# A change to a kernel

A Trainium2 kernel in raw Bass. Each change is traced through the code before it is run; then its result is given, and at the end why.

## The inputs

From the reference program:

~~~python
kernel_name = 'mk_xattn_ffn_d2_seqx_r4_080c63'
~~~

The reference program's inputs, by name, type and shape:

~~~text
x: float32 [16, 128, 512]
ctx_2048: float32 [16, 128, 512]
mask_BxS2_bk0: bool [16, 128]
mask_Bx1xSxS_fk0: float32 [16, 1, 128, 128]
L0_ffn_w_gate: float32 [2048, 512]
L0_ffn_w_up: float32 [2048, 512]
L0_ffn_w_down: float32 [512, 2048]
L1_xattn_Wq: float32 [512, 512]
L1_xattn_Wk: float32 [512, 512]
L1_xattn_Wv: float32 [512, 512]
L1_xattn_Wo: float32 [512, 512]
L1_xattn_gate: float32 [1, 32, 1, 1]
L1_ffn_gate_w: float32 [12, 512]
L1_ffn_w1: float32 [12, 64, 512]
L1_ffn_w2: float32 [12, 512, 64]
L1_ffn_w3: float32 [12, 64, 512]
~~~

## The kernel

This version passes the check below. Parts that the changes do not touch are left out, as marked.

~~~python
from contextlib import ExitStack
import numpy as np
import concourse.bass as bass
from concourse import mybir
ALU = mybir.AluOpType
ACT = mybir.ActivationFunctionType
F32 = mybir.dt.float32
F16 = mybir.dt.float16
BF16 = mybir.dt.bfloat16
U8 = mybir.dt.uint8
AX = mybir.AxisListType.X
P = 128
B = 16
D = 512
KT = D // P
F = 2048
FC = F // 512
FT = F // P
WN = 4
WCH = D * F // P // WN
H = 32
HD = D // H
NG = 16
E = 12
EF = 64
EH = E * EF
HALF = EH // 2
ET = EH // P
TOPK = 2
CAP = int(np.ceil(B * P / E * 1.25))
# ... lines 31 to 44 stand in the diff
        return t[:, bass.ds(self.at(1), 1)]
def wait(eng, sem, value):
    if not (isinstance(value, int) and value <= 0):
# ... lines 48 to 54 stand in the diff
        step(at, sum(t >= s for s in stages)) if stages else step(at)
    pairs = (B - lag - 1) // 2
    last = lag + 1 + 2 * pairs
    for t in range(lag + 1):
# ... lines 59 to 64 stand in the diff
    for t in range(last, B + lag):
        staged(t, static(t))
class Link:
    def __init__(self, eng, sem, per=0):
        self.eng, self.sem, self.per, self.n, self.b = eng, sem, per, 0, None
    def start(self, b):
        assert self.n in (0, self.per), (self.sem, self.n)
        self.b, self.n = b, 0
    def __call__(self, ins):
        self.n += 1
        ins.then_inc(self.sem, 1)
        self.eng.wait_ge(self.sem, self.n if self.b is None else self.b.at(self.per, self.n))
def bc(ap, shape):
    return ap.broadcast_to(shape)
def build(nc, x_in, ctx_in, ctxT_in, mmask_in, amaskT, wg_in, wu_in, wd_in, wq_in, wk_in, wv_in, wo_in,
          hgate_in, gw_in, w1_in, w3_in, w2_in, rope_in, out):
    with ExitStack() as ctx:
        def sb(name, shape, dt=F32, at=ctx):
            return at.enter_context(nc.sbuf_tensor(name, shape, dt))
        used_sems = []
        def sem(name):
            used_sems.append(nc.alloc_semaphore(name=name))
            return used_sems[-1]
        bank = [ctx.enter_context(nc.psum_tensor(f"bank{i}", [P, 512], F32)) for i in range(8)]
# ... lines 89 to 91 left out
        ident_f = sb("ident_f", [P, P])
        ident_h = sb("ident_h", [P, P], F16)
        ident_b = sb("ident_b", [P, P], BF16)
        stats = sb("stats", [P, B, 6])
        mean = sb("mean", [P, B])
        var = sb("var", [P, B])
        rstd = sb("rstd", [P, B])
# ... lines 99 to 103 left out
        def finish_stats(eng, link):
            link(eng.tensor_tensor(t16[0][:], stats[:, :, 1], stats[:, :, 4], ALU.add))
            link(eng.tensor_scalar(mean[:], t16[0][:], 0.5, None, ALU.mult))
            link(eng.tensor_tensor(t16[1][:], stats[:, :, 1], stats[:, :, 4], ALU.subtract))
            link(eng.tensor_tensor(t16[2][:], t16[1][:], t16[1][:], ALU.mult))
            link(eng.tensor_tensor(t16[0][:], stats[:, :, 2], stats[:, :, 5], ALU.add))
            link(eng.tensor_scalar(t16[0][:], t16[0][:], 1.0 / D, None, ALU.mult))
            link(eng.scalar_tensor_tensor(var[:], t16[2][:], 0.25, t16[0][:], ALU.mult, ALU.add))
            return eng.tensor_scalar(vare[:], var[:], LN_EPS, None, ALU.add)
        attn_w = sb("attn_w", [P, 4, 2, KT, D], F16)
        wmean = sb("wmean", [P, 3])
        tern_at = ExitStack()
        tern = [sb(n, [P, KT, F], BF16, tern_at) for n in ("wg_t", "wu_t")] + [sb("wd_t", [P, FT, D], BF16, tern_at)]
# ... lines 117 to 127 left out
        with ExitStack() as part:
# ... lines 129 to 169 left out
            block = part.enter_context(nc.Block())
            @block.sync
            def _(sp):
                sp.dma_start(mask_words[:],
                             mmask_in.rearrange("b m -> (b m)").partition_broadcast(P)).then_inc(mask_loaded, 16)
                def step(at):
                    if b := at(0):
                        settle(sp, root_set)
                        wait(sp, p1_stats, b.at(1, -1))
                        n = bass.ds(b.at(1), 1)
                        sp.dma_start(b.of(x), x_in[n, :, :].rearrange("a p d -> (a p) d")).then_inc(x_loaded[b.p], 16)
                        settle(sp, root_set)
                        wait(sp, p1_scores, b.at(1, -1))
                        sp.dma_start(ctxT[b.p][:], ctxT_in[n, :, :].rearrange("a (k p) m -> p (a k) m", p=P))\
                            .then_inc(ctxT_loaded[b.p], 16)
                    if b := at(1):
                        settle(sp, root_set)
                        wait(sp, p1_read, b.at(1, -1))
                        sp.dma_start(ctxn[b.p][:], ctx_in[bass.ds(b.at(1), 1), :, :].rearrange("a p d -> (a p) d"))\
                            .then_inc(ctxn_loaded[b.p], 16)
                run_steps(sp, 1, step)
            @block.scalar
            def _(act):
                def step(at, stage):
# ... lines 194 to 204 left out
                    if b := at(2):
                        act.wait_ge(p1_prT, b.at(1, 1))
                        wait(act, p1_read, b.at(1, -1))
                        nc.scalar.activation(prT[b.p][:], bank[4 + b.p][:, 0:P], ACT.Copy).then_inc(p1_prTs, 1)
# ... lines 209 to 212 left out
                    if (b := at(0)) and stage:
# ... lines 214 to 217 left out
                        nc.scalar.activation(scrap, raw[m][:, bass.ds(b.at(WCH, -WCH * WN * stage), WCH)], ACT.Abs,
                                             accum_out=wsum[:, m, bass.ds(n, 1)]).then_inc(w_abs, 1)
# ... lines 220 to 227 left out
            def _(pool):
                nc.gpsimd.memset(root[:], -0.5).then_inc(root_set, 1)
                nc.gpsimd.memset(ones, 1.0).then_inc(w_ones, 1)
                pool.wait_ge(root_set, 1)
                for n, t in enumerate((ident_f, ident_h, ident_b)):
                    nc.gpsimd.memset(t[:], 0.0).then_inc(ident_zero, 1)
                    pool.wait_ge(ident_zero, n + 1)
                    nc.gpsimd.affine_select(out=t[:], in_=t[:], compare_op=ALU.not_equal, fill=1.0, base=0,
                                            pattern=[[-1, P]], channel_multiplier=1).then_inc(ident_ready, 1)
                def step(at):
                    if b := at(0):
                        pool.wait_ge(p1_stats, b.at(1, 1))
                        wait(pool, p1_xn, b.at(1, -1))
                        nc.gpsimd.tensor_tensor(rs[b.p][:], ve[b.p][:], root[:, 0:1], ALU.pow)\
                            .then_inc(p1_rstd, 1)
                run_steps(pool, 0, step)
            @block.vector
            def _(dve):
# ... lines 246 to 250 left out
                def step(at):
                    if b := at(2):
# ... lines 253 to 257 left out
                        nc.vector.tensor_reduce(nmx[b.p][:], sm[b.p][:], AX, ALU.max, negate=True).then_inc(p1_max, 1)
                    if b := at(1):
                        dve.wait_ge(p1_rstd, b.at(1, 1))
                        wait(dve, p1_xT, b.at(1, -1))
                        nc.vector.tensor_scalar(xn[b.p][:], b.of(x), mv[b.p][:, 0:1], rs[b.p][:, 0:1],
                                                ALU.subtract, ALU.mult).then_inc(p1_xn, 1)
# ... lines 264 to 306 left out
            def _(pe):
                pe.wait_ge(ident_ready, 3)
                pe.wait_ge(w_ones, 1)
                def step(at):
                    if b := at(1):
                        pe.wait_ge(p1_xn, b.at(1, 1))
                        wait(pe, p1_xTs, b.at(1, -1))
                        for k in range(KT):
                            ins = nc.tensor.transpose(bank[b.p][:, k * P:(k + 1) * P], xn[b.p][:, k * P:(k + 1) * P],
# ... lines 316 to 321 left out
                    if b := at(1):
# ... lines 323 to 325 left out
                        for k in range(KT):
                            ins = nc.tensor.matmul(bank[2 + b.p][:, 0:P], xnT[b.p][:, k, :], ctxT[b.p][:, k, :],
# ... lines 328 to 340 left out
        with ExitStack() as part:
# ... lines 342 to 394 left out
            BT, BG, BU, BH, BD = 0, (1, 2), (3, 4), (5, 6), 7
            @block.sync
            def _(sp):
                for m, w in enumerate((wq_in, wk_in, wv_in, wo_in)):
                    if m >= 2:
                        sp.wait_ge(aw_split, m - 1)
                    sp.dma_start(aw[m % 2][:].rearrange("p (k n) -> p k n", k=KT),
                                 w.rearrange("(k p) n -> p k n", p=P)).then_inc(aw_loaded[m % 2], 16)
# ... lines 403 to 420 left out
                def step(at):
                    if b := at(0):
                        rms(b)
                        if b.i is None and b.off < 4:
                            split(b.off)
# ... lines 426 to 499 left out
                def hidden(b, c):
                    s = slice(c * 512, (c + 1) * 512)
                    dve.wait_ge(silu_done, b.at(FC, c + 1))
                    dve.wait_ge(up_done, b.at(FC, c + 1))
                    nc.vector.tensor_tensor(h[b.p][:, s], sg[c % 2][:], bank[BU[c % 2]][:], ALU.mult)\
                        .then_inc(h_done, 1)
                    dve.wait_ge(h_done, b.at(FC, c + 1))
                    nc.vector.tensor_reduce(am4[b.p][:, c:c + 1], h[b.p][:, s], AX, ALU.max,
                                            apply_absolute_value=True).then_inc(amax_done, 1)
# ... lines 509 to 598 left out
                def step(at):
                    if b := at(1):
                        gate_up(b)
                    if b := at(0):
                        transpose_x(b)
                    if b := at(3):
                        down(b)
                    if b := at(2):
                        transpose_h(b)
                run_steps(pe, 3, step)
        tern_at.close()
        moe_raw = sb("moe_raw", [P, 3, KT * EH])
        with ExitStack() as part:
# ... lines 612 to 646 left out
            BS, BP, BO, BGEN = (0, 1), (2, 3), (4, 5), (6, 7)
# ... lines 648 to 653 left out
                def step(at):
                    if b := at(0):
                        settle(sp, vaug_set)
                        wait(sp, ctx_split, b.at(1, -1))
                        n = bass.ds(b.at(1), 1)
                        sp.dma_start(ctxf[b.p][:], ctxT_in[n, :, :].rearrange("a (k p) m -> p (a k) m", p=P))\
                            .then_inc(s_in[b.p], 16)
                        settle(sp, vaug_set)
                        wait(sp, s_free, b.at(8, -8))
                        sp.dma_start(amask[b.p][:], amaskT[n, :, :].rearrange("a q k -> (a q) k"))\
                            .then_inc(s_in[b.p], 16)
                        if b.i is None and b.off == 1:
                            for j, (w, kt) in enumerate(((w1_in, KT), (w3_in, KT), (w2_in, ET))):
                                sp.dma_start(moe_raw[:, j, :].rearrange("p (k n) -> p k n", k=kt),
                                             w.rearrange("(k p) n -> p k n", p=P)).then_inc(moe_loaded, 16)
                run_steps(sp, 1, step)
            @block.gpsimd
            def _(pool):
# ... lines 672 to 698 left out
                def subtract(b, n):
# ... lines 700 to 703 left out
                def step(at):
                    b0, b1 = at(0), at(1)
                    if b0:
                        split_ctx(b0)
                        lr.start(b0)
                    for n in range(10):
                        if b1 and n < 8:
                            subtract(b1, n)
                        if b0 and 4 <= n < 7:
                            rotate(b0, 0, n - 4, q_out, (q_hi, q_lo), q_rot)
                        if b0 and n >= 7:
                            rotate(b0, 1, n - 7, k_out, (k_hi, k_lo), k_rot)
                run_steps(pool, 2, step)
            @block.scalar
            def _(act):
# ... lines 719 to 746 left out
                def high(b, j, src, arrived, turned, done):
                    act.wait_ge(arrived, b.at(1, 1))
                    wait(act, turned, b.at(2))
                    dst = stack[j][:, :, 0:2, :] if j == 0 else stack[j][:, :, 0:4:2, :]
# ... lines 751 to 801 left out
            def _(dve):
# ... lines 803 to 818 left out
                def adapter_max(b, n):
# ... lines 820 to 825 left out
                    nc.vector.tensor_tensor(sm4[i][:], s, bc(mx4[i][:].rearrange("p (h a) -> p h a", a=1), [P, 4, P]),
                                            ALU.subtract).then_inc(sub_dve, 1)
                def norm(b, c):
# ... lines 829 to 834 left out
                    if c < 2:
                        wait(dve, otr_done, b.at(1))
                        nc.vector.tensor_tensor(o[:, hs, :], g[:, :, 0:HD], rzb, ALU.mult).then_inc(norm_done, 1)
                    else:
                        ln(nc.vector.tensor_tensor(rz16[:], rz16[:], tg[:, hs], ALU.mult))
                        ln(nc.vector.tensor_tensor(oad[:], g[:, :, 0:HD], rzb, ALU.mult))
                        nc.vector.tensor_tensor(o[:, hs, :], o[:, hs, :], oad[:], ALU.add).then_inc(norm_done, 1)
                def low(b, j, src, hi, turned, done):
                    dve.wait_ge(hi, b.at(1, 1))
# ... lines 844 to 846 left out
                    nc.vector.tensor_tensor(bot, bc(src.rearrange("p h (a d) -> p h a d", a=1), [P, H, 2, HD]), top,
                                            ALU.subtract).then_inc(done, 1)
                def copy_stack(b, j, turned):
                    dve.wait_ge(turned, b.at(2, 2))
                    wait(dve, s_done, b.at(NG, -NG))
                    nc.vector.tensor_copy(stT[b.p][j][:, 8:16, :].rearrange("p k t -> p (k t)"),
                                          bank16(BGEN[1], F16)).then_inc(st_dve, 1)
                def step(at):
# ... lines 855 to 857 left out
                    for n in range(NG):
                        if n == 0 and b0:
                            wait(dve, xT_done, b0.at(1))
                            nc.vector.tensor_scalar(lnx[:], b0.of(x), b0.col(mean), b0.col(rstd),
                                                    ALU.subtract, ALU.mult).then_inc(ln_done, 1)
# ... lines 863 to 884 left out
                        if n == 11 and b2:
                            dve.wait_ge(wo_done, b2.at(1, 1))
                            nc.vector.tensor_tensor(b2.of(x), bank[BGEN[0]][:], b2.of(x), ALU.add).then_inc(p3_x, 1)
                        if 12 <= n < 15 and b0:
                            copy_stack(b0, n - 12, (tq_done, tk_done, ta_done)[n - 12])
                        if n == 15 and b2:
                            dve.wait_ge(p3_x, b2.at(1, 1))
                            nc.vector.bn_stats(b2.of(stats), b2.of(x)).then_inc(p3_done, 1)
                run_steps(dve, 2, step)
            @block.tensor
            def _(pe):
                pe.wait_ge(vaug_set, 8)
                def project(g, parts, m, done):
                    hi, lo = parts
                    whi, wlo = attn_w[:, m, 0], attn_w[:, m, 1]
                    for k in range(KT):
                        nc.tensor.matmul(bank[g][:], hi[:, k, :], whi[:, k, :], start=(k == 0), stop=False)
                        nc.tensor.matmul(bank[g][:], hi[:, k, :], wlo[:, k, :], start=False, stop=False)
                        ins = nc.tensor.matmul(bank[g][:], lo[:, k, :], whi[:, k, :], start=False, stop=(k == KT - 1))
                    ins.then_inc(done, 1)
                def scores(b, n):
                    u, e = n % 8 // 2, n % 2
                    rows = slice(64 * e, 64 * e + 64)
# ... lines 908 to 916 left out
                    for j in range(4):
                        ins = nc.tensor.matmul(bank[BS[e]][:, j * P:(j + 1) * P], stT[b.p][0][rows, 4 * u + j, :],
                                               stT[b.p][1 if n < 8 else 2][rows, 4 * u + j, :], start=True, stop=True)
                    ins.then_inc(s_done, 1)
                def turn_probs(b, n):
                    pe.wait_ge(exp_done, b.at(NG, n + 1))
                    wait(pe, t_out, b.at(NG, n - 1))
                    for j in range(4):
                        ins = nc.tensor.transpose(bank[BP[n % 2]][:, j * P:(j + 1) * P], sm4[n % 4][:, j, :], ident_f[:])
                    ins.then_inc(t_done, 1)
                def read_values(b, n):
# ... lines 928 to 934 left out
                    for j in range(4):
                        ins = nc.tensor.matmul(bank[BO[c % 2]][32 * j:32 * j + 32, g * P:(g + 1) * P],
                                               vaug[b.p][n // 8][:, 4 * (n % 8) + j, :], pT[n % 2][:, j, :],
                                               start=True, stop=True)
                    ins.then_inc(pv_done, 1)
                def turn_back(b, c, g):
                    pe.wait_ge(o_out, b.at(4, c + 1))
                    for i in range(4):
                        ins = nc.tensor.transpose(bank[g][:, i * P:(i + 1) * P], oT[:, c, i * P:(i + 1) * P], ident_f[:])
                    ins.then_inc(bt_done, 1)
                def turn_stack(b, j, hi, lo, turned):
                    pe.wait_ge(hi, b.at(1, 1))
                    pe.wait_ge(lo, b.at(1, 1))
                    flat = stack[j][:].rearrange("p h s d -> p (h s d)")
                    for half in range(2):
                        if j == 0 and half:
                            pe.wait_ge(av_out, b.at(1, 1))
                        for k in range(8):
                            ins = nc.tensor.transpose(bank16(BGEN[half], F16)[:, k * P:(k + 1) * P],
                                                      flat[:, (8 * half + k) * P:(8 * half + k + 1) * P], ident_h[:])
                        ins.then_inc(turned, 1)
                def general(at, n):
                    b0, b1, b2 = at(0), at(1), at(2)
                    g0, g1 = BGEN
                    if n == 1 and b0:
                        pe.wait_ge(ln_done, b0.at(1, 1))
                        wait(pe, st_dve, b0.at(3))
                        for k in range(KT):
                            ins = nc.tensor.transpose(bank[g1][:, k * P:(k + 1) * P], lnx[:, k * P:(k + 1) * P], ident_f[:])
                        ins.then_inc(xT_done, 1)
# ... lines 965 to 986 left out
                    if n == 8 and b2:
                        pe.wait_ge(norm_done, b2.at(4, 4))
                        for k in range(KT):
                            ins = nc.tensor.transpose(bank[g0][:, k * P:(k + 1) * P],
                                                      o[:].rearrange("p h d -> p (h d)")[:, k * P:(k + 1) * P], ident_f[:])
                        ins.then_inc(otr_done, 1)
# ... lines 993 to 1007 left out
                        pe.wait_ge(st_dve, b0.at(3, 1))
                        turn_stack(b0, 1, k_hi, k_lo, tk_done)
                    if n == 14 and b0:
                        pe.wait_ge(st_act, b0.at(3, 2))
                        pe.wait_ge(st_dve, b0.at(3, 2))
                        turn_stack(b0, 2, ak_hi, ak_lo, ta_done)
                def step(at):
                    for n in range(NG):
                        if b := at(1):
                            scores(b, n)
                        general(at, n)
                        b, m = group(at, n, 2)
                        if b:
                            turn_probs(b, m)
                        b, m = group(at, n, 3)
                        if b:
                            read_values(b, m)
                run_steps(pe, 2, step)
        used_sems.remove(moe_loaded)
# ... lines 1027 to 1083 stand in the diff
                finish_stats(nc.vector, link).then_inc(p4_var, 1)
                dve.wait_ge(gw_loaded, 16)
# ... lines 1086 to 1167 stand in the diff
            block = part.enter_context(nc.Block())
# ... lines 1169 to 1198 stand in the diff
                        wait(act, y_done, b.at(1, -1))
                        hi = hTp[b.p][0][:].rearrange("p k t -> p (k t)")
                        nc.scalar.activation(hi[:, 0:CUT], bank[2 * b.p][:], ACT.Copy)
                        nc.scalar.activation(hi[:, CUT:EH], bank[2 * b.p + 1][:, 0:EH - CUT], ACT.Copy).then_inc(h_hi, 1)
# ... lines 1203 to 1268 stand in the diff
                        wait(pe, h_lo, b.at(1, -1))
                        for k in range(ET):
                            dst = bank[2 * b.p + k // 4][:, (k % 4) * P:(k % 4 + 1) * P]
                            ins = nc.tensor.transpose(dst, hw[b.p][:, k * P:(k + 1) * P], ident_f[:])
# ... lines 1273 to 1279 stand in the diff
                            nc.tensor.matmul(bank[4 + b.p][:], hi[:, k, :], w2p[:, 0, k, :], start=(k == 0), stop=False)
                            nc.tensor.matmul(bank[4 + b.p][:], hi[:, k, :], w2p[:, 1, k, :], start=False, stop=False)
                            ins = nc.tensor.matmul(bank[4 + b.p][:], lo[:, k, :], w2p[:, 0, k, :], start=False,
                                                   stop=(k == ET - 1))
                        ins.then_inc(y_done, 1)
                run_steps(pe, 1, step)
def rope_tables():
    inv = 1.0 / 10000.0 ** (np.arange(0, HD, 2, dtype=np.float32) / HD)
    freqs = np.outer(np.arange(P, dtype=np.float32), inv)
    emb = np.concatenate([freqs, freqs], -1)
    cos, sin = np.cos(emb), np.sin(emb)
    sin[:, :HD // 2] *= -1
    scale = np.float32(HD ** -0.5)
    iota = np.broadcast_to(np.arange(E), (P, E))
    return np.concatenate([cos * scale, sin * scale, cos, sin, iota], -1).astype(np.float32)
def stack_order():
    order = np.empty(H, np.int64)
    for head in range(H):
        n, j = divmod(head, 4)
        order[2 * (4 * (n // 2) + j) + n % 2] = head
    return (order[:, None] * HD + np.arange(HD)).ravel()
def kernel(**inputs):
# ... lines 1302 to 1305 left out
    arrays = {
# ... lines 1307 to 1320 left out
        "w1": a["L1_ffn_w1"].reshape(EH, D).T,
        "w3": a["L1_ffn_w3"].reshape(EH, D).T,
        "w2": a["L1_ffn_w2"].transpose(0, 2, 1).reshape(EH, D),
# ... lines 1324 to 1333 left out
~~~

## The check

Each version is built for the chip and then run in the instruction-level simulator with its race detector on. The run must end, and the outputs must be finite and agree with the reference within bounds. A version can fail by a data race, a semaphore race, a deadlock, NaN or inf, wrong values, a read of memory that it has not written, or a refusal by the build. The simulator fills memory that was never written with NaN and refuses most reads of bytes that still belong to an earlier tile.

## Change 1, to the kernel above

~~~diff
--- before.py
+++ after.py
@@ -31,14 +31,16 @@
 MAGIC = 1.5 * 2.0 ** 23
 LN_EPS, RMS_EPS, Q_EPS = 1e-5, 1e-6, 1e-5
 class Batch:
-    def __init__(self, i, off):
-        self.i, self.off, self.p = i, off, off % 2
+    def __init__(self, i, off, stride=2):
+        self.i, self.off, self.p, self.stride = i, off, off % 2, stride
     def at(self, per, more=0):
         n = per * self.off + more
-        return n if self.i is None else self.i * (2 * per) + n
+        return n if self.i is None else self.i * (self.stride * per) + n
     def turn(self, per, more=0):
         n = per * (self.off // 2) + more
-        return n if self.i is None else self.i * per + n
+        return n if self.i is None else self.i * (self.stride // 2 * per) + n
+    def pair(self):
+        return [Batch(self.i, 2 * self.off + v, 2 * self.stride) for v in range(2)]
     def of(self, t):
         return t[:, bass.ds(self.at(1), 1), :].rearrange("p a n -> p (a n)")
     def col(self, t):
@@ -48,7 +50,7 @@
         eng.wait_ge(sem, value)
 def settle(eng, sem):
     eng.wait_ge(sem, 1)
-def run_steps(eng, lag, step, stages=()):
+def run_steps(eng, lag, step, stages=(), between=None):
     def static(t):
         return lambda k: Batch(None, t - k) if 0 <= t - k < B else None
     def staged(t, at):
@@ -59,6 +61,8 @@
         staged(t, static(t))
     starts = [lag + 1] + [s for s in stages if lag + 1 < s < last]
     for first, end in zip(starts, starts[1:] + [last]):
+        if between and first in stages:
+            between(stages.index(first) + 1)
         with eng.Fori(0, (end - first) // 2) as i:
             for u in range(2):
                 staged(first, lambda k, u=u: Batch(i, first + u - k))
@@ -1027,57 +1031,99 @@
         nc.clear_and_free_semaphores(used_sems)
         used_sems = [moe_loaded]
         nc.all_engine_barrier()
+        xT4 = attn_w[:].rearrange("p m s k n -> p (m s k n)").rearrange("p (b j c) -> p b j c", b=B, j=2)
         w2p = sb("w2p", [P, 2, ET, D], F16)
         hid = sb("hid", [P, B, EH])
-        logits = sb("logits", [P, B, E])
-        moe_link = sem("moe_link")
+        wt = sb("wt", [P, B, E])
+        w2_split = sem("w2_split")
         with ExitStack() as part:
             w13 = sb("w13", [P, 2, 2, KT, EH], F16, part)
             gwf = sb("gwf", [P, KT, E], F32, part)
             gwp = sb("gwp", [P, 2, KT, E], F16, part)
             l4x = [sb(f"l4x{i}", [P, D], F32, part) for i in range(2)]
-            xT4 = [[sb(f"xT4_{i}_{j}", [P, KT, P], F16, part) for j in range(2)] for i in range(2)]
             za = [sb(f"za{i}", [P, HALF], F32, part) for i in range(2)]
             z = [sb(f"z{i}", [P, EH], F32, part) for i in range(2)]
+            def r3(name):
+                return sb(name, [P, B, E], F32, part)
+            logits, eq, lg2 = r3("logits"), r3("eq"), r3("lg2")
+            iota = sb("iota", [P, E], F32, part)
+            oh = sb("oh", [P, TOPK, B, E], F32, part)
+            ohb = sb("ohb", [P, TOPK, B, E], BF16, part)
+            COUNTS = TOPK * B * E
+            pos = moe_raw[:, 0, 0:COUNTS].rearrange("p (s e) -> p s e", e=E)
+            tot, cum = (moe_raw[:, 0, n * COUNTS:(n + 1) * COUNTS].rearrange("p (e s) -> p e s", e=E) for n in (1, 2))
+            cand = moe_raw[:, 0, 3 * COUNTS:3 * COUNTS + B * E].rearrange("p (b e) -> p b e", e=E)
+            m = [sb(f"m{i}", [P, B], F32, part) for i in range(4)]
+            rw = [sb(f"rw{i}", [P, B], F32, part) for i in range(3)]
+            tri = sb("tri", [P, P], BF16, part)
+            one = sb("one", [P, P], BF16, part)
+            segs = sb("segs", [P, E, TOPK * B], F32, part)
             gw_loaded, w_high, w_low, p4_link, p4_var, p4_rstd, gw_high, gw_split = (
                 sem(n) for n in ("gw_loaded", "w_high", "w_low", "p4_link", "p4_var", "p4_rstd", "gw_high", "gw_split"))
             p4_xn, p4_xT, p4_hi, p4_lo, lg_done, lg_out, a_done, b_done, a_out, z_done, hid_done = (
                 sem(n) for n in ("p4_xn", "p4_xT", "p4_hi", "p4_lo", "lg_done", "lg_out", "a_done", "b_done",
                                  "a_out", "z_done", "hid_done"))
+            iota_loaded, tri_zero, tri_ready, segs_zero, segs_ready, rt_link, rt_diff, rt_exp, rt_oh, rt_tot = (
+                sem(n) for n in ("iota_loaded", "tri_zero", "tri_ready", "segs_zero", "segs_ready", "rt_link", "rt_diff",
+                                 "rt_exp", "rt_oh", "rt_tot"))
             block = part.enter_context(nc.Block())
+            STAGES = (B // 2, B // 2 + 2, B // 2 + 4, B // 2 + 6)
+            BLG, BA, BB, BTRI, BONE = (2, 7), (3, 4), (5, 6), 0, 7
             def w_part(j, hl):
                 t = w13[:, j, hl] if j < 2 else w2p[:, hl]
                 return t.rearrange("p k n -> p (k n)")
+            def rows(b, j):
+                return xT4[:, bass.ds(b.at(1), 1), j, :].rearrange("p a n -> p (a n)")
             @block.sync
             def _(sp):
                 sp.dma_start(gwf[:], gw_in.rearrange("(k p) e -> p k e", p=P)).then_inc(gw_loaded, 16)
+                sp.dma_start(iota[:], rope_in[:, 4 * HD:4 * HD + E]).then_inc(iota_loaded, 16)
             @block.gpsimd
             def _(pool):
+                pool.wait_ge(moe_loaded, 48)
+                nc.gpsimd.tensor_copy(w_part(1, 0), moe_raw[:, 1, :]).then_inc(w_high, 1)
                 pool.wait_ge(p4_var, 1)
                 nc.gpsimd.tensor_tensor(rstd[:], vare[:], root[:], ALU.pow).then_inc(p4_rstd, 1)
-                pool.wait_ge(moe_loaded, 48)
-                nc.gpsimd.tensor_copy(w_part(2, 0), moe_raw[:, 2, :]).then_inc(moe_link, 1)
-                pool.wait_ge(moe_link, 1)
-                nc.gpsimd.tensor_tensor(w_part(2, 1), moe_raw[:, 2, :], w_part(2, 0), ALU.subtract).then_inc(moe_link, 1)
+                nc.gpsimd.memset(one[:], 1.0).then_inc(tri_zero, 1)
+                nc.gpsimd.memset(tri[:], 1.0).then_inc(tri_zero, 1)
+                pool.wait_ge(tri_zero, 2)
+                nc.gpsimd.affine_select(out=tri[:], in_=tri[:], compare_op=ALU.is_gt, fill=0.0, base=0,
+                                        pattern=[[1, P]], channel_multiplier=-1).then_inc(tri_ready, 1)
+                nc.gpsimd.memset(segs[:], 1.0).then_inc(segs_zero, 1)
+                pool.wait_ge(segs_zero, 1)
+                nc.gpsimd.memset(segs[:, :, 0:1], 0.0).then_inc(segs_ready, 1)
+                nc.gpsimd.tensor_copy(w_part(2, 0), moe_raw[:, 2, :]).then_inc(w2_split, 1)
+                pool.wait_ge(w2_split, 1)
+                nc.gpsimd.tensor_tensor(w_part(2, 1), moe_raw[:, 2, :], w_part(2, 0), ALU.subtract).then_inc(w2_split, 1)
             @block.scalar
             def _(act):
                 act.wait_ge(moe_loaded, 48)
-                for j in range(2):
-                    nc.scalar.activation(w_part(j, 0), moe_raw[:, j, :], ACT.Copy).then_inc(w_high, 1)
-                def step(at):
-                    if b := at(1):
-                        act.wait_ge(p4_xT, b.at(1, 1))
-                        wait(act, b_done, b.at(2, -2))
-                        nc.scalar.activation(xT4[b.p][0][:].rearrange("p k t -> p (k t)"), bank[b.p][:], ACT.Copy)\
-                            .then_inc(p4_hi, 1)
-                    if b := at(2):
-                        for i in range(2):
-                            act.wait_ge(a_done, b.at(2, i + 1))
-                            wait(act, z_done, b.at(2, i - 1))
-                            nc.scalar.activation(za[i][:], bank[3 + i][:, 0:HALF], ACT.Copy).then_inc(a_out, 1)
+                nc.scalar.activation(w_part(0, 0), moe_raw[:, 0, :], ACT.Copy).then_inc(w_high, 1)
+                def z_half(b, i):
+                    act.wait_ge(a_done, b.at(2, i + 1))
+                    wait(act, z_done, b.at(2, i - 1))
+                    nc.scalar.activation(za[i][:], bank[BA[i]][:, 0:HALF], ACT.Copy).then_inc(a_out, 1)
+                def step(at, stage):
+                    if b := at(1):
+                        z_half(b, 0)
+                    if (b := at(0)) and stage == 0:
+                        for c in b.pair():
+                            act.wait_ge(p4_xT, c.at(1, 1))
+                            nc.scalar.activation(rows(c, 0), bank[c.p][:], ACT.Copy).then_inc(p4_hi, 1)
+                    if b := at(1):
+                        z_half(b, 1)
                         act.wait_ge(z_done, b.at(2, 2))
                         nc.scalar.activation(b.of(hid), z[b.p][:], ACT.Silu).then_inc(hid_done, 1)
-                run_steps(act, 2, step)
+                    if (b := at(0)) and stage == 0:
+                        for c in b.pair():
+                            act.wait_ge(lg_done, c.at(1, 1))
+                            nc.scalar.activation(c.of(logits), bank[BLG[c.p]][:, 0:E], ACT.Copy)\
+                                .then_inc(lg_out, 1)
+                def between(stage):
+                    if stage == 4:
+                        act.wait_ge(rt_diff, 1)
+                        nc.scalar.activation(rw[1][:], rw[0][:], ACT.Exp).then_inc(rt_exp, 1)
+                run_steps(act, 1, step, STAGES, between)
             @block.vector
             def _(dve):
                 link = Link(dve, p4_link)
@@ -1086,82 +1132,129 @@
                 nc.vector.tensor_copy(gwp[:, 0], gwf[:]).then_inc(gw_high, 1)
                 dve.wait_ge(gw_high, 1)
                 nc.vector.tensor_tensor(gwp[:, 1], gwf[:], gwp[:, 0], ALU.subtract).then_inc(gw_split, 1)
-                for j in range(2):
-                    dve.wait_ge(w_high, j + 1)
-                    nc.vector.tensor_tensor(w_part(j, 1), moe_raw[:, j, :], w_part(j, 0), ALU.subtract)\
-                        .then_inc(w_low, 1)
                 dve.wait_ge(p4_rstd, 1)
-                def step(at):
-                    if b := at(0):
-                        wait(dve, p4_xT, b.at(1, -1))
-                        nc.vector.tensor_scalar(l4x[b.p][:], b.of(x), b.col(mean), b.col(rstd),
-                                                ALU.subtract, ALU.mult).then_inc(p4_xn, 1)
-                    if b := at(1):
-                        dve.wait_ge(p4_hi, b.at(1, 1))
-                        nc.vector.tensor_tensor(xT4[b.p][1][:].rearrange("p k t -> p (k t)"), bank[b.p][:],
-                                                xT4[b.p][0][:].rearrange("p k t -> p (k t)"), ALU.subtract)\
-                            .then_inc(p4_lo, 1)
-                    if b := at(2):
-                        dve.wait_ge(lg_done, b.at(1, 1))
-                        nc.vector.tensor_copy(b.of(logits), bank[2][:, 0:E]).then_inc(lg_out, 1)
+                def z_half(b, i):
+                    if i == 0:
                         wait(dve, hid_done, b.at(1, -1))
-                        for i in range(2):
-                            dve.wait_ge(a_out, b.at(2, i + 1))
-                            dve.wait_ge(b_done, b.at(2, i + 1))
-                            nc.vector.tensor_tensor(z[b.p][:, i * HALF:(i + 1) * HALF], za[i][:],
-                                                    bank[5 + i][:, 0:HALF], ALU.mult).then_inc(z_done, 1)
-                run_steps(dve, 2, step)
+                    dve.wait_ge(a_out, b.at(2, i + 1))
+                    dve.wait_ge(b_done, b.at(2, i + 1))
+                    nc.vector.tensor_tensor(z[b.p][:, i * HALF:(i + 1) * HALF], za[i][:],
+                                            bank[BB[i]][:, 0:HALF], ALU.mult).then_inc(z_done, 1)
+                def step(at, stage):
+                    if (b := at(0)) and stage == 0:
+                        for c in b.pair():
+                            wait(dve, p4_xT, c.at(1, -1))
+                            nc.vector.tensor_scalar(l4x[c.p][:], c.of(x), c.col(mean), c.col(rstd),
+                                                    ALU.subtract, ALU.mult).then_inc(p4_xn, 1)
+                    if (b := at(0)) and b.i is None and b.off == 0:
+                        dve.wait_ge(w_high, 2)
+                        for j in range(2):
+                            nc.vector.tensor_tensor(w_part(j, 1), moe_raw[:, j, :], w_part(j, 0), ALU.subtract)\
+                                .then_inc(w_low, 1)
+                    if b := at(1):
+                        z_half(b, 0)
+                    if (b := at(0)) and stage == 0:
+                        for c in b.pair():
+                            dve.wait_ge(p4_hi, c.at(1, 1))
+                            nc.vector.tensor_tensor(rows(c, 1), bank[c.p][:], rows(c, 0), ALU.subtract)\
+                                .then_inc(p4_lo, 1)
+                    if b := at(1):
+                        z_half(b, 1)
+                rlink = Link(dve, rt_link)
+                v = nc.vector
+                def over_e(t):
+                    return bc(t.rearrange("p (b a) -> p b a", a=1), [P, B, E])
+                def largest(s):
+                    src = logits if s == 0 else lg2
+                    rlink(v.tensor_reduce(m[s][:], src[:], AX, ALU.max))
+                    rlink(v.tensor_tensor(eq[:], src[:], over_e(m[s][:]), ALU.is_equal))
+                    rlink(v.scalar_tensor_tensor(cand, eq[:], -100.0,
+                                                 bc(iota[:].rearrange("p (a e) -> p a e", a=1), [P, B, E]),
+                                                 ALU.mult, ALU.add))
+                    rlink(v.tensor_reduce(m[2][:], cand, AX, ALU.min))
+                    rlink(v.tensor_tensor(oh[:, s], cand, over_e(m[2][:]), ALU.is_equal))
+                def between(stage):
+                    if stage == 2:
+                        dve.wait_ge(lg_out, B)
+                        dve.wait_ge(iota_loaded, 16)
+                        largest(0)
+                        rlink(v.scalar_tensor_tensor(lg2[:], oh[:, 0], -3e38, logits[:], ALU.mult, ALU.add))
+                    elif stage == 3:
+                        largest(1)
+                        v.tensor_copy(ohb[:], oh[:]).then_inc(rt_oh, 1)
+                        v.tensor_tensor(rw[0][:], m[1][:], m[0][:], ALU.subtract).then_inc(rt_diff, 1)
+                    elif stage == 4:
+                        dve.wait_ge(rt_tot, 2)
+                        dve.wait_ge(segs_ready, 1)
+                        rlink(v.tensor_copy(tot, bank[BONE][:, 0:COUNTS].rearrange("p (s e) -> p e s", e=E)))
+                        rlink(v.tensor_tensor_scan(cum.rearrange("p e s -> p (e s)"),
+                                                   segs[:].rearrange("p e s -> p (e s)"),
+                                                   tot.rearrange("p e s -> p (e s)"), 0.0, ALU.mult, ALU.add))
+                        rlink(v.tensor_tensor(cum, cum, tot, ALU.subtract))
+                        rlink(v.tensor_tensor(pos, bank[BTRI][:, 0:COUNTS].rearrange("p (s e) -> p s e", e=E),
+                                              cum.rearrange("p e s -> p s e"), ALU.add))
+                        rlink(v.scalar_tensor_tensor(pos, pos, float(CAP), oh[:].rearrange("p s b e -> p (s b) e"),
+                                                     ALU.is_lt, ALU.mult))
+                run_steps(dve, 1, step, STAGES, between)
+                dve.wait_ge(rt_exp, 1)
+                rlink(v.tensor_scalar(m[2][:], rw[1][:], 1.0, None, ALU.add))
+                rlink(v.reciprocal(m[3][:], m[2][:]))
+                rlink(v.tensor_tensor(rw[2][:], rw[1][:], m[3][:], ALU.mult))
+                rlink(v.tensor_tensor(wt[:], pos[:, 0:B, :], over_e(m[3][:]), ALU.mult))
+                rlink(v.tensor_tensor(eq[:], pos[:, B:2 * B, :], over_e(rw[2][:]), ALU.mult))
+                v.tensor_tensor(wt[:], wt[:], eq[:], ALU.add)
             @block.tensor
             def _(pe):
-                pe.wait_ge(gw_split, 1)
-                pe.wait_ge(w_low, 2)
-                def product(dst, parts, whi, wlo, done):
-                    hi, lo = parts
+                def product(dst, b, whi, wlo, done):
+                    hi, lo = (rows(b, j).rearrange("p (k t) -> p k t", k=KT) for j in range(2))
                     for k in range(KT):
                         nc.tensor.matmul(dst, hi[:, k, :], whi[:, k], start=(k == 0), stop=False)
                         nc.tensor.matmul(dst, hi[:, k, :], wlo[:, k], start=False, stop=False)
                         ins = nc.tensor.matmul(dst, lo[:, k, :], whi[:, k], start=False, stop=(k == KT - 1))
                     ins.then_inc(done, 1)
-                def step(at):
-                    if b := at(1):
-                        pe.wait_ge(p4_xn, b.at(1, 1))
-                        wait(pe, p4_lo, b.at(1, -1))
-                        for k in range(KT):
-                            ins = nc.tensor.transpose(bank[b.p][:, k * P:(k + 1) * P], l4x[b.p][:, k * P:(k + 1) * P],
-                                                      ident_f[:])
-                        ins.then_inc(p4_xT, 1)
-                    if b := at(2):
+                def hidden(b, i):
+                    s = slice(i * HALF, (i + 1) * HALF)
+                    if b.i is None and b.off == 0:
+                        pe.wait_ge(w_low, 2)
+                    if i == 0:
                         pe.wait_ge(p4_lo, b.at(1, 1))
-                        wait(pe, lg_out, b.at(1))
-                        product(bank[2][:, 0:E], xT4[b.p], gwp[:, 0], gwp[:, 1], lg_done)
-                        for i in range(2):
-                            s = slice(i * HALF, (i + 1) * HALF)
-                            wait(pe, a_out, b.at(2, i - 1))
-                            product(bank[3 + i][:, 0:HALF], xT4[b.p], w13[:, 0, 0, :, s], w13[:, 0, 1, :, s], a_done)
-                            wait(pe, z_done, b.at(2, i - 1))
-                            product(bank[5 + i][:, 0:HALF], xT4[b.p], w13[:, 1, 0, :, s], w13[:, 1, 1, :, s], b_done)
-                run_steps(pe, 2, step)
+                    wait(pe, a_out, b.at(2, i - 1))
+                    product(bank[BA[i]][:, 0:HALF], b, w13[:, 0, 0, :, s], w13[:, 0, 1, :, s], a_done)
+                    wait(pe, z_done, b.at(2, i - 1))
+                    product(bank[BB[i]][:, 0:HALF], b, w13[:, 1, 0, :, s], w13[:, 1, 1, :, s], b_done)
+                def step(at, stage):
+                    if b := at(1):
+                        hidden(b, 0)
+                    if (b := at(0)) and stage == 0:
+                        for c in b.pair():
+                            pe.wait_ge(p4_xn, c.at(1, 1))
+                            wait(pe, p4_lo, c.at(1, -1))
+                            for k in range(KT):
+                                ins = nc.tensor.transpose(bank[c.p][:, k * P:(k + 1) * P],
+                                                          l4x[c.p][:, k * P:(k + 1) * P], ident_f[:])
+                            ins.then_inc(p4_xT, 1)
+                    if b := at(1):
+                        hidden(b, 1)
+                    if (b := at(0)) and stage == 0:
+                        if b.i is None and b.off == 0:
+                            pe.wait_ge(gw_split, 1)
+                        for c in b.pair():
+                            pe.wait_ge(p4_lo, c.at(1, 1))
+                            wait(pe, lg_out, c.at(1, -1))
+                            product(bank[BLG[c.p]][:, 0:E], c, gwp[:, 0], gwp[:, 1], lg_done)
+                def between(stage):
+                    if stage == 4:
+                        pe.wait_ge(rt_oh, 1)
+                        pe.wait_ge(tri_ready, 1)
+                        pe.wait_ge(p4_lo, B)
+                        flat = ohb[:].rearrange("p s b e -> p (s b e)")
+                        nc.tensor.matmul(bank[BTRI][:, 0:COUNTS], tri[:], flat, start=True, stop=True).then_inc(rt_tot, 1)
+                        nc.tensor.matmul(bank[BONE][:, 0:COUNTS], one[:], flat, start=True, stop=True).then_inc(rt_tot, 1)
+                run_steps(pe, 1, step, STAGES, between)
         with ExitStack() as part:
-            def r3(name, n=E, dt=F32):
-                return sb(name, [P, B, n], dt, part)
-            iota = sb("iota", [P, E], F32, part)
-            eq, cand, lg2, oh = r3("eq"), r3("cand"), r3("lg2"), sb("oh", [P, TOPK, B, E], F32, part)
-            ohb = sb("ohb", [P, TOPK, B, E], BF16, part)
-            pos = sb("pos", [P, TOPK * B, E], F32, part)
-            m = [sb(f"m{i}", [P, B], F32, part) for i in range(4)]
-            rw = [sb(f"rw{i}", [P, B], F32, part) for i in range(3)]
-            tri = sb("tri", [P, P], BF16, part)
-            one = sb("one", [P, P], BF16, part)
-            segs = sb("segs", [P, E, TOPK * B], F32, part)
-            tot = sb("tot", [P, E, TOPK * B], F32, part)
-            cum = sb("cum", [P, E, TOPK * B], F32, part)
-            wt = r3("wt")
             hw = [sb(f"hw{i}", [P, EH], F32, part) for i in range(2)]
             hTp = [[sb(f"hTp{i}_{j}", [P, ET, P], F16, part) for j in range(2)] for i in range(2)]
             res = [sb(f"res{i}", [P, D], F32, part) for i in range(2)]
-            iota_loaded, tri_zero, tri_ready, segs_zero, segs_ready, rt_link, rt_diff, rt_exp, rt_oh, rt_tot = (
-                sem(n) for n in ("iota_loaded", "tri_zero", "tri_ready", "segs_zero", "segs_ready", "rt_link", "rt_diff",
-                                 "rt_exp", "rt_oh", "rt_tot"))
             hw_done, hT_done, h_hi, h_lo, y_done, res_done = (
                 sem(n) for n in ("hw_done", "hT_done", "h_hi", "h_lo", "y_done", "res_done"))
             stored = [sem(f"stored{i}") for i in range(2)]
@@ -1169,30 +1262,17 @@
             CUT = 4 * P
             @block.sync
             def _(sp):
-                sp.dma_start(iota[:], rope_in[:, 4 * HD:4 * HD + E]).then_inc(iota_loaded, 16)
                 def step(at):
                     if b := at(0):
-                        settle(sp, tri_ready)
+                        settle(sp, w2_split)
                         sp.wait_ge(res_done, b.at(1, 1))
                         sp.dma_start(out[bass.ds(b.at(1), 1), :, :].rearrange("a p d -> (a p) d"), res[b.p][:])\
                             .then_inc(stored[b.p], 16)
                 run_steps(sp, 1, step)
                 for i in range(2):
                     sp.wait_ge(stored[i], 16 * (B // 2))
-            @block.gpsimd
-            def _(pool):
-                nc.gpsimd.memset(one[:], 1.0).then_inc(tri_zero, 1)
-                nc.gpsimd.memset(tri[:], 1.0).then_inc(tri_zero, 1)
-                pool.wait_ge(tri_zero, 2)
-                nc.gpsimd.affine_select(out=tri[:], in_=tri[:], compare_op=ALU.is_gt, fill=0.0, base=0,
-                                        pattern=[[1, P]], channel_multiplier=-1).then_inc(tri_ready, 1)
-                nc.gpsimd.memset(segs[:], 1.0).then_inc(segs_zero, 1)
-                pool.wait_ge(segs_zero, 1)
-                nc.gpsimd.memset(segs[:, :, 0:1], 0.0).then_inc(segs_ready, 1)
             @block.scalar
             def _(act):
-                act.wait_ge(rt_diff, 1)
-                nc.scalar.activation(rw[1][:], rw[0][:], ACT.Exp).then_inc(rt_exp, 1)
                 def step(at):
                     if b := at(0):
                         act.wait_ge(hT_done, b.at(1, 1))
@@ -1203,66 +1283,26 @@
                 run_steps(act, 1, step)
             @block.vector
             def _(dve):
-                link = Link(dve, rt_link)
-                v = nc.vector
-                def over_e(t):
-                    return bc(t.rearrange("p (b a) -> p b a", a=1), [P, B, E])
-                dve.wait_ge(iota_loaded, 16)
-                for s in range(TOPK):
-                    src = logits if s == 0 else lg2
-                    link(v.tensor_reduce(m[s][:], src[:], AX, ALU.max))
-                    link(v.tensor_tensor(eq[:], src[:], over_e(m[s][:]), ALU.is_equal))
-                    link(v.scalar_tensor_tensor(cand[:], eq[:], -100.0,
-                                                bc(iota[:].rearrange("p (a e) -> p a e", a=1), [P, B, E]),
-                                                ALU.mult, ALU.add))
-                    link(v.tensor_reduce(m[2][:], cand[:], AX, ALU.min))
-                    link(v.tensor_tensor(oh[:, s], cand[:], over_e(m[2][:]), ALU.is_equal))
-                    if s == 0:
-                        link(v.scalar_tensor_tensor(lg2[:], oh[:, 0], -3e38, logits[:], ALU.mult, ALU.add))
-                v.tensor_copy(ohb[:], oh[:]).then_inc(rt_oh, 1)
-                v.tensor_tensor(rw[0][:], m[1][:], m[0][:], ALU.subtract).then_inc(rt_diff, 1)
-                dve.wait_ge(rt_exp, 1)
-                link(v.tensor_scalar(m[2][:], rw[1][:], 1.0, None, ALU.add))
-                link(v.reciprocal(m[3][:], m[2][:]))
-                link(v.tensor_tensor(rw[2][:], rw[1][:], m[3][:], ALU.mult))
-                dve.wait_ge(rt_tot, 2)
-                dve.wait_ge(segs_ready, 1)
-                link(v.tensor_copy(tot[:], bank[7][:, 0:TOPK * B * E].rearrange("p (s e) -> p e s", e=E)))
-                link(v.tensor_tensor_scan(cum[:].rearrange("p e s -> p (e s)"), segs[:].rearrange("p e s -> p (e s)"),
-                                          tot[:].rearrange("p e s -> p (e s)"), 0.0, ALU.mult, ALU.add))
-                link(v.tensor_tensor(cum[:], cum[:], tot[:], ALU.subtract))
-                link(v.tensor_tensor(pos[:], bank[6][:, 0:TOPK * B * E].rearrange("p (s e) -> p s e", e=E),
-                                     cum[:].rearrange("p e s -> p s e"), ALU.add))
-                link(v.scalar_tensor_tensor(pos[:], pos[:], float(CAP), oh[:].rearrange("p s b e -> p (s b) e"),
-                                            ALU.is_lt, ALU.mult))
-                link(v.tensor_tensor(wt[:], pos[:, 0:B, :], over_e(m[3][:]), ALU.mult))
-                link(v.tensor_tensor(eq[:], pos[:, B:2 * B, :], over_e(rw[2][:]), ALU.mult))
-                link(v.tensor_tensor(wt[:], wt[:], eq[:], ALU.add))
                 def step(at):
                     if b := at(0):
                         wait(dve, hT_done, b.at(1, -1))
-                        v.tensor_tensor(hw[b.p][:].rearrange("p (e f) -> p e f", e=E),
+                        nc.vector.tensor_tensor(hw[b.p][:].rearrange("p (e f) -> p e f", e=E),
                                         hid[:, bass.ds(b.at(1), 1), :].rearrange("p a (e f) -> p (a e) f", e=E),
                                         bc(wt[:, bass.ds(b.at(1), 1), :].rearrange("p a (e f) -> p (a e) f", f=1),
                                            [P, E, EF]), ALU.mult).then_inc(hw_done, 1)
                     if b := at(2):
                         dve.wait_ge(y_done, b.at(1, 1))
                         wait(dve, stored[b.p], b.turn(16))
-                        v.tensor_tensor(res[b.p][:], bank[4 + b.p][:], b.of(x), ALU.add).then_inc(res_done, 1)
+                        nc.vector.tensor_tensor(res[b.p][:], bank[4 + b.p][:], b.of(x), ALU.add).then_inc(res_done, 1)
                     if b := at(0):
                         dve.wait_ge(h_hi, b.at(1, 1))
                         hi, lo = (hTp[b.p][j][:].rearrange("p k t -> p (k t)") for j in range(2))
-                        v.tensor_tensor(lo[:, 0:CUT], bank[2 * b.p][:], hi[:, 0:CUT], ALU.subtract)
-                        v.tensor_tensor(lo[:, CUT:EH], bank[2 * b.p + 1][:, 0:EH - CUT], hi[:, CUT:EH], ALU.subtract)\
+                        nc.vector.tensor_tensor(lo[:, 0:CUT], bank[2 * b.p][:], hi[:, 0:CUT], ALU.subtract)
+                        nc.vector.tensor_tensor(lo[:, CUT:EH], bank[2 * b.p + 1][:, 0:EH - CUT], hi[:, CUT:EH], ALU.subtract)\
                             .then_inc(h_lo, 1)
                 run_steps(dve, 2, step)
             @block.tensor
             def _(pe):
-                pe.wait_ge(rt_oh, 1)
-                pe.wait_ge(tri_ready, 1)
-                flat = ohb[:].rearrange("p s b e -> p (s b e)")
-                nc.tensor.matmul(bank[6][:, 0:TOPK * B * E], tri[:], flat, start=True, stop=True).then_inc(rt_tot, 1)
-                nc.tensor.matmul(bank[7][:, 0:TOPK * B * E], one[:], flat, start=True, stop=True).then_inc(rt_tot, 1)
                 def step(at):
                     if b := at(0):
                         pe.wait_ge(hw_done, b.at(1, 1))
@@ -1273,7 +1313,7 @@
                         ins.then_inc(hT_done, 1)
                     if b := at(1):
                         pe.wait_ge(h_lo, b.at(1, 1))
-                        pe.wait_ge(moe_link, 2)
+                        pe.wait_ge(w2_split, 2)
                         wait(pe, res_done, b.at(1, -1))
                         hi, lo = hTp[b.p]
                         for k in range(ET):
~~~

### Trace

1. The hunks in order.
 - `Batch` gains `stride` and `pair()`. `run_steps` gains `between`.
 - Buffers: `xT4` becomes a view of `attn_w`. `wt` is moved outward. `logits`, `eq`, `lg2`, `iota`, `oh`, `ohb`, `m`, `rw`, `tri`, `one`, `segs` move into the first expert part. `pos`, `tot`, `cum`, `cand` become views of `moe_raw[:, 0]`. The router semaphores move along, and `w2_split` replaces `moe_link`.
 - Banks: `BLG` 2/7, `BA` 3/4, `BB` 5/6, `BTRI` 0, `BONE` 7, transposes in 0/1.
 - Sync loads `iota`. Pool takes `w_part(1, 0)`, `tri`, `one`, `segs` and the w2 split.
 - ACT, DVE and PE run lag 1 with pairs in stage 0 and router work in `between`.
 - The last part loses its router and its gpsimd body. Its waits use `w2_split`.

2. Loop arithmetic. With B=16 and lag=1, pairs=7 and last=16. Static trips are t=0,1. Loops cover [2,8), [8,10), [10,12), [12,14), [14,16), then static t=16. `between` is called with 1, 2, 3, 4 before t=8, 10, 12, 14. In the loop from 2, `pair()` gives `i*4 + 2*(2+u) + v`: i=0 gives 4..7, and i=2, u=1, v=1 gives 15. Static trips give 0..3. All 16 batches are covered once, with parity v. `turn` keeps `stride // 2 = 1`, so old users are unchanged.

3. Does `xT4` fit its storage? `attn_w` holds 4·2·4·512 = 16384 fp16 per partition, and 16·2·512 = 16384. Its last readers are in the attention part, and `nc.all_engine_barrier()` precedes. Each `rows(c, 0)` is written by ACT, each `rows(c, 1)` by DVE after `p4_hi`, and PE reads after `p4_lo ≥ c+1`. No slot is reused. The stationary operand now has a register offset, but its partition dimension is whole and its inner 128 elements are contiguous, which is a legal access pattern.

4. Views of `moe_raw[:, 0]`: COUNTS=384, so pos 0:384, tot 384:768, cum 768:1152, cand 1152:1344, all inside 3072. Do they overwrite w1 too early? The first write is `cand` at stage 2. ACT's read of w1 ends with `w_high`, which DVE waits for at 2. DVE's own read ends with `w_low`; PE waits `w_low` 2 before `hidden(0, 0)`, whose `b_done` DVE awaits long before t=10. Pool's late reads touch only `moe_raw[:, 2]`. Ordered.

5. `w_high` now has two incrementing engines, ACT and Pool. The only wait is `dve.wait_ge(w_high, 2)`, and total increments are exactly 2, so it can only mean both. No ambiguous partial wait exists. Pool does its half before waiting for `p4_var`, so DVE and Pool form no cycle.

6. PSUM reuse in pairs. At t=5, c=10: PE waits `p4_lo ≥ 9`, so batch 8 has left bank 0. c=11 waits 10, so batch 9 has left bank 1. ACT reads first and DVE reads after `p4_hi`, so the two do not read together. Logits c waits `lg_out ≥ c-1`, right for the two BLG banks. `hidden(b, i)` waits `a_out` and `z_done` at 2b+i-1, which means index 2b+i-2 was consumed, the same bank. `za[i]` has the same z wait. `z[b.p]` waits `hid_done ≥ b-1`. `l4x[c.p]` waits `p4_xT ≥ c-1`.

7. Deadlock within step t. DVE normalises 2t, 2t+1 needing `p4_xT` ≥ 2t-1 and 2t, met by the previous step. PE runs `hidden(t-1, 0)`, where at t=1 `p4_lo ≥ 1` was met in step 0. ACT copies half 0, DVE multiplies half 0. PE transposes the pair, ACT copies hi, DVE subtracts lo, then half 1 on all three, and last the logits on PE and ACT. ACT's wait `z_done ≥ 2b+2` follows its hi copies, which DVE needs first. No wait points forward. At t=0, `w_high` precedes DVE's lo copies, and neither producer depends on DVE for it.

8. The router. Stage 2 waits `lg_out` 16, produced by ACT in step 7. Stage 3 emits `rt_oh` and `rt_diff`. PE at stage 4 waits `rt_oh`, `tri_ready`, `p4_lo` 16; all are produced by code ahead of DVE's stage-4 wait. `p4_lo` 16 means batch 14 and its hi copy have left bank 0. `rt_oh` follows `lg_out` 16, so bank 7 is free. PE's steps up to 13 need `z_done` at most 24, which DVE has issued by step 12. DVE then waits `rt_tot` 2. ACT's Exp waits `rt_diff`, and DVE collects `rt_exp` after step 16. No cycle.

9. Values. Selection is unchanged, with `rlink` after each dependent operation. `m[2]` is overwritten only after both `oh` halves are made. `pos` reads one PSUM operand (bank 0) and one SBUF operand. `tri` gives the prefix into BTRI and `one` the totals into BONE, matching the consumers. The final sum is `wt` = slot 0 × 1/(1+e) plus slot 1 × e/(1+e), as before.

10. Space, in bytes. Persistent: x 32768 (its line is left out, its shape taken from use), `attn_w` 32768, `moe_raw` 36864, `w2p` 12288, `hid` 49152, `wt` 768, identities 1024, giving 165632. Part: `w13` 24576, gate weights 384, `l4x` 4096, `za` 3072, `z` 6144, three r3 2304, `iota` 48, `oh` 1536, `ohb` 768, `m`/`rw` 448, `tri`/`one` 512, `segs` 1536, giving 45424. Sum 211056. Stats, mean, var, rstd, `vare`, `t16`, `wmean` add about 850, near 211.9 KB. The Trainium skill's SBUF page leaves about 208 KiB = 212992. That leaves roughly 1 KB, and some persistent allocations are unprinted. It is tight, but the printed total fits.

11. The last `wt` add carries no increment, and the next block's first `hw` reads `wt` on DVE. The skill's VectorE page says the DRAIN does not make such a read safe, so the order must come from the Block boundary. What that boundary does is not printed. The next block also overlays `hw`, `hTp` and `res` on freed storage with no visible barrier, and the earlier code carried `logits` from DVE into a new block with only an `iota` wait. The structure thus needs an ordering boundary anyway. This remains a residual risk, not a shown fault.

12. Last part: `settle(sp, w2_split)` and `pe.wait_ge(w2_split, 2)` match Pool's two increments; `w2_split` is not cleared in between. `w_part(2, 1)` waits for `w2_split` 1 before reading the high half, which covers the cores. `tri_zero` 2 and `segs_zero` 1 are kept for Pool's overlays.

13. No certain fault emerges. The riskiest new access is the router's write into `moe_raw[:, 0]`, closed by `dve.wait_ge(w_high, 2)` and the `w_low` to `b_done` chain. Bank 0 reuse is closed by `pe.wait_ge(p4_lo, B)`. Tight space and the unlinked `wt` write leave some doubt. The forecast is a pass.

Verdict before the run: it passes the check (chance of passing: 80 in 100).

### Result

The version passed the check.

## Why change 1 passed

A near version failed with a data race:

~~~text
PsumBankConflict: PSUM bank conflict (core 0): PE WRITE(bank2) and the earlier Activation READ(bank2) both use PSUM bank 2, partitions 0-31, and nothing orders them: the earlier instruction is Activation instruction #1056 and engine PE is only synchronized with Activation instructions through #1055.
Prior Instruction I-7680 : ACT Activation wait:S[lg_done]>=1 out=[dt.float32@logits_set:[[192, 128], [1, 12]]] in=[dt.float32@bank2_set:[[512, 128], [1, 12]], 0, 1, 0] func=ActivationFunctionType.Copy  update:S[lg_out]++1
[cut]
~~~

From that version to this one:

~~~diff
--- before.py
+++ after.py
@@ -1069,5 +1069,5 @@
             block = part.enter_context(nc.Block())
             STAGES = (B // 2, B // 2 + 2, B // 2 + 4, B // 2 + 6)
-            BLG, BA, BB, BTRI, BONE = 2, (3, 4), (5, 6), 0, 7
+            BLG, BA, BB, BTRI, BONE = (2, 7), (3, 4), (5, 6), 0, 7
             def w_part(j, hl):
                 t = w13[:, j, hl] if j < 2 else w2p[:, hl]
@@ -1118,5 +1118,5 @@
                         for c in b.pair():
                             act.wait_ge(lg_done, c.at(1, 1))
-                            nc.scalar.activation(c.of(logits), bank[BLG][:, c.p * P:c.p * P + E], ACT.Copy)\
+                            nc.scalar.activation(c.of(logits), bank[BLG[c.p]][:, 0:E], ACT.Copy)\
                                 .then_inc(lg_out, 1)
                 def between(stage):
@@ -1242,5 +1242,5 @@
                             pe.wait_ge(p4_lo, c.at(1, 1))
                             wait(pe, lg_out, c.at(1, -1))
-                            product(bank[BLG][:, c.p * P:c.p * P + E], c, gwp[:, 0], gwp[:, 1], lg_done)
+                            product(bank[BLG[c.p]][:, 0:E], c, gwp[:, 0], gwp[:, 1], lg_done)
                 def between(stage):
                     if stage == 4:
~~~

The easiest place to break was the logits pair. In each stage-0 step, PE runs `product` for two batches `c` back to back. Against ACT's logits reads it is held by `wait(pe, lg_out, c.at(1, -1))`, that is `lg_out >= c-1`, which proves batches up to c-2 were read out. For c=1 the value is 0, so there is no wait on `lg_out` at all; the `p4_lo` wait beside it covers ACT's hi copies, which ACT issues before its logits copies.

That is enough only if neighbouring batches use different banks. `BLG = (2, 7)` with `bank[BLG[c.p]][:, 0:E]` gives this: the last user of a bank is batch c-2. Bank 7 later serves `BONE`. PE waits `rt_oh` first, and DVE produces that after `dve.wait_ge(lg_out, B)`.

The near version kept the same wait but put both parities in bank 2, at columns `c.p * P`. Its message shows the ACT read with `wait:S[lg_done]>=1`, batch 0's copy to `logits`, and a PE write to bank 2 that nothing orders after it. The writer is likely batch 1's product; the message does not name that instruction. Disjoint columns do not help. The rule is in the message ("both use PSUM bank 2, partitions 0-31") and in the Trainium skill's PSUM page: two engines must not use one bank and quadrant at once, whatever the columns.

The trace in hindsight. The forecast was right. Step 6 decided it: "Logits c waits `lg_out ≥ c-1`, right for the two BLG banks", which is exactly what the near version lacked.

Step 9 is false in "`m[2]` is overwritten only after both `oh` halves are made". `largest(1)` overwrites `m[2]` before `oh[:, 1]` is made; what holds is that `oh[:, 0]` is already complete, each operation being followed by its `rlink` wait.

The sums of step 10 recount correctly (165632 + 45424 = 211056). They rested partly on unprinted allocations; the result settles that the space suffices. Step 11 rested on what the Block boundary does, which is not printed; the result settles the `wt` and overlay doubts for the checker, while a chip run is not shown.

To carry over. When a change issues two batches back to back on one engine, check that the distance the reuse wait proves (here c-2) matches the number of PSUM banks rotated; separate columns of one bank do not keep PE's write apart from another engine's read.
